# Earlier right-hand sums for the final aggregation product, held in on-chip buffers left over from the score phase

A Trainium2 kernel in Tile, reviewed for correctness before it was run.

## The reference

~~~python
import numpy as np
import jax
import jax.numpy as jnp
def _softmax(x, axis=-1):
    return jax.nn.softmax(x, axis=axis)
def _gelu(x):
    return jax.nn.gelu(x, approximate=True)
def _silu(x):
    return jax.nn.silu(x)
def _sigmoid(x):
    return jax.nn.sigmoid(x)
def _layernorm(x, axis=-1, eps=1e-5):
    m = jnp.mean(x, axis=axis, keepdims=True)
    v = jnp.var(x, axis=axis, keepdims=True)
    return (x - m) / jnp.sqrt(v + eps)
def _scatter_add(tgt, idx, src, axis=0):
    return tgt.at[idx].add(src)
def _segment_sum(src, seg, n):
    return jax.ops.segment_sum(src, seg, n)
kernel_name = 'mk_adj_resnorm_d2_adj_512_050c91'
def setup_inputs(seed: int = 0):
    np.random.seed(seed)
    _w = jnp.asarray
    def _rec_inputs():
        import jax
        import jax.numpy as jnp
        _gk = jax.random.key(seed)
        x = -0.0002928 + 1 * jax.random.normal(jax.random.fold_in(_gk, 1), (3327, 512), jnp.float32)
        _a = jax.random.bernoulli(jax.random.fold_in(_gk, 2), 0.00961827, (3327, 3327))
        _af = _a.astype(jnp.float32)
        adj = _af
        return x, adj
    x, adj = _rec_inputs()
    def _L0_gnn_setup():
        import jax, jax.numpy as jnp
        import numpy as np
        N = 8192
        D = 512
        L = 2
        NEG_SLOPE = 0.01
        def _gat_layer(x, W, adj):
            proj = x @ W
            Wh, Ws = jnp.split(proj, 2, axis=-1)
            scores = Wh @ Ws.T
            a = jax.nn.softmax(scores, axis=-1) * adj
            out = a @ Wh
            out = out + x
            return jax.nn.leaky_relu(out, NEG_SLOPE)
        key = jax.random.key(seed)
        k1, k2, k3 = jax.random.split(key, 3)
        inputs = jax.random.normal(k1, (N, D), dtype=jnp.float32)
        adj = jax.random.randint(k2, (N, N), 0, 2).astype(jnp.float32)
        W_stack = jax.random.normal(k3, (L, D, 2 * D), dtype=jnp.float32) * (1.0 / np.sqrt(D))
        return {'inputs': inputs, 'adj': adj, 'W_stack': W_stack}
    _L0_gnn_all = _L0_gnn_setup()
    _L0_gnn_in = {k: v for k, v in _L0_gnn_all.items() if k in ('W_stack', )}
    del _L0_gnn_all
    def _L1_gnn_setup():
        import jax, jax.numpy as jnp
        import numpy as np
        def _bin_sign(v):
            return jnp.sign(v)
        def _bin_sign_z(v):
            return jnp.maximum(jnp.sign(v), 0.0)
        key = jax.random.key(seed)
        k1, k2, k3 = jax.random.split(key, 3)
        N, D_IN, D_OUT = (8192, 512, 512)
        x = jax.random.normal(k1, (N, D_IN), dtype=jnp.float32)
        support = jax.random.uniform(k2, (N, N), dtype=jnp.float32)
        weight = jax.random.normal(k3, (D_OUT, D_IN), dtype=jnp.float32)
        return {'x': x, 'support': support, 'weight': weight}
    _L1_gnn_all = _L1_gnn_setup()
    _L1_gnn_in = {k: v for k, v in _L1_gnn_all.items() if k in ('weight', )}
    del _L1_gnn_all
    return {
        "x": x,
        "adj": adj,
        "L0_gnn_W_stack": _L0_gnn_in["W_stack"],
        "L1_gnn_weight": _L1_gnn_in["weight"],
    }
def reference(x, adj, L0_gnn_W_stack, L1_gnn_weight):
    import jax
    import jax.numpy as jnp
    def _L0_gnn_ref(inputs, adj, W_stack):
        import jax, jax.numpy as jnp
        import numpy as np
        N = 8192
        D = 512
        L = 2
        NEG_SLOPE = 0.01
        def _gat_layer(x, W, adj):
            proj = x @ W
            Wh, Ws = jnp.split(proj, 2, axis=-1)
            scores = Wh @ Ws.T
            a = jax.nn.softmax(scores, axis=-1) * adj
            out = a @ Wh
            out = out + x
            return jax.nn.leaky_relu(out, NEG_SLOPE)
        x = inputs
        for l in range(W_stack.shape[0]):
            x = _gat_layer(x, W_stack[l], adj)
        return x
    def _L1_gnn_ref(x, support, weight):
        import jax, jax.numpy as jnp
        import numpy as np
        def _bin_sign(v):
            return jnp.sign(v)
        def _bin_sign_z(v):
            return jnp.maximum(jnp.sign(v), 0.0)
        bw = _bin_sign(weight)
        ba = _bin_sign_z(x)
        xw = ba @ bw.T
        out = support @ xw
        return jax.nn.relu(out)
    x = _layernorm(x + _L0_gnn_ref(x, adj, L0_gnn_W_stack), axis=-1)
    x = _layernorm(x + _L1_gnn_ref(x, adj, L1_gnn_weight), axis=-1)
    return x
_drawn_inputs = setup_inputs
def setup_inputs(seed=0):
    import zlib
    import numpy as np
    out = dict(_drawn_inputs(seed))
    spreads = {}
    factors = {}
    for name, (base, spread) in spreads.items():
        noise = np.random.default_rng([zlib.crc32(name.encode()), seed]).standard_normal(out[name].shape)
        drawn = base * np.exp(spread * noise) if base else spread * noise
        out[name] = jnp.asarray(drawn.astype(out[name].dtype))
    for name, factor in factors.items():
        out[name] = (out[name] * factor).astype(out[name].dtype)
    return out
~~~

## The kernel before

This version passed the check below.

Parts that the change does not touch are left out, as marked.

~~~python
from contextlib import ExitStack
import concourse.bass as bass
import concourse.tile as tile
from concourse import mybir
from concourse.bass import ts
from concourse.masks import make_identity
from concourse._compat import with_exitstack
F32 = mybir.dt.float32
F16 = mybir.dt.float16
F8 = mybir.dt.float8e4
BF16 = mybir.dt.bfloat16
I32 = mybir.dt.int32
AF = mybir.ActivationFunctionType
ALU = mybir.AluOpType
AX = mybir.AxisListType
PSUM = bass.MemoryType.PSUM
P = 128
CT = 4
CW = CT * P
B = 32
HW = CW // 2
NEG_SLOPE = 0.01
EPS = 1e-5
FAR = -1e30
# ... lines 25 to 33 left out
):
    nc = tc.nc
    N, D = x.shape
    L = w_stack.shape[0]
    KD = D // P
    HD = D // 2
    NT = -(-N // P)
    NC = -(-NT // CT)
    NQ = NT // 2
# ... lines 43 to 53 left out
    keep = ctx.enter_context(tc.tile_pool(name="keep", bufs=1))
    ring = ctx.enter_context(tc.tile_pool(name="ring", bufs=2))
    ops = ctx.enter_context(tc.tile_pool(name="ops", bufs=2))
    small = ctx.enter_context(tc.tile_pool(name="small", bufs=4))
    ps_ch = ctx.enter_context(tc.tile_pool(name="ps_ch", bufs=3, space=PSUM))
    ps_acc = ctx.enter_context(tc.tile_pool(name="ps_acc", bufs=4, space=PSUM))
    ps_tr = ctx.enter_context(tc.tile_pool(name="ps_tr", bufs=1, space=PSUM))
    LOOK = 2 * NQ + 4
    SBUFS = LOOK + 3
    def slot(shape, dtype, name):
        return ring.tile(shape, dtype, tag="s", bufs=SBUFS, name=name)
    ident = keep.tile([P, P], F32, name="ident")
    make_identity(nc, ident)
    ident_h = keep.tile([P, P], BF16, name="ident_h")
    nc.vector.tensor_copy(ident_h, ident)
    eps = keep.tile([P, 1], F32, name="eps")
    nc.vector.memset(eps, EPS)
    mv = keep.tile([P, NT, 2], F32, name="mv")
    nc.vector.memset(mv, 1.0)
    rstd = keep.tile([P, NT], F32, name="rstd")
    cnt = keep.tile([P, NQ * NQ], F16, name="cnt")
    nc.vector.memset(cnt, 0.0)
    pad = P - rows(NT - 1)
    there = keep.tile([P, 2], F32, name="there")
    nc.vector.reduce_sum(there[:, 0:1], ident[:, : P - pad], axis=AX.X)
    nc.vector.tensor_scalar(there[:, 1:2], there[:, 0:1], -1.0, -FAR, ALU.add, ALU.mult)
    wh = [keep.tile([P, 3, HD], F32, name=f"wh{q}") for q in range(NQ)]
# ... lines 81 to 119 left out
    def seven(lane, name, multiply, c11, c12, c21, c22):
        pool, tag = lane
        bank, held = {}, {}
        def product(i, b, start):
            if start:
                bank[b] = pool.tile([P, HW], F32, tag=tag, name=f"p{b}_{name}")
# ... lines 126 to 143 left out
    LEFT = dict(zip(range(1, 8), (A11, A12, S4, A22, S1, S2, S3)))
    RIGHT = dict(zip(range(1, 8), (B11, B21, B22, T4, T1, T2, T3)))
    def left_sums(a11, a12, a21, a22, s1, s2, s3, s4, eng=nc.vector, between=lambda: None):
        eng.tensor_tensor(s1, a21, a22, ALU.add)
        eng.tensor_tensor(s2, s1, a11, ALU.subtract)
        between()
        eng.tensor_tensor(s3, a11, a21, ALU.subtract)
        eng.tensor_tensor(s4, a12, s2, ALU.subtract)
    def right_sums(b11, b12, b21, b22, t1, t2, t3, t4):
        nc.vector.tensor_tensor(t1, b12, b11, ALU.subtract)
        nc.vector.tensor_tensor(t2, b22, t1, ALU.subtract)
# ... lines 155 to 164 left out
    w_rows, w_laid, wT, m_of, wsum_of, x_first, keys_first = ({} for _ in range(7))
    def turn_x(xT, a, xt):
        nc.vector.transpose(
            xT[:, :, ts(a, P)].rearrange("p k (r v) -> p r k v", v=B),
            xt.rearrange("p r (u k) -> p r k u", u=B),
        )
    def key_sums(l, q, a, xT, between=lambda: None):
        j1, j2 = ts(2 * a, P), ts(2 * a + 1, P)
        s12 = slot([P, 2, 2, P], F32, f"s12_{l}_{q}")
# ... lines 174 to 187 left out
    def transpose_w(l, h, k, lane):
        pool, tag = lane
        pt = pool.tile([P, D], F32, tag=tag, name=f"pwT_{l}_{h}_{k}")
# ... lines 191 to 213 left out
    def sums_w(l):
        wsum_of[l] = ops.tile([P, 4, 2, HD], F32, tag="gs", name=f"wsum_{l}")
# ... lines 216 to 224 left out
    def product_m(l, lane):
        pm = {}
        def one(d, k):
            if k == 0:
                pool, tag = lane
                pm[d] = pool.tile([P, D], F32, tag=tag, name=f"pm_{l}_{d}")
# ... lines 231 to 236 left out
    def project(l, pre):
# ... lines 238 to 252 left out
        def transpose_first(lane):
            pool, tag = lane
            xTs[0] = pre.tile([P, KD, CW], F32, tag="xT", bufs=2, name=f"xT_{l}_0")
            pts = [pool.tile([P, CW], F32, tag=tag, name=f"pxt_{l}_{k}") for k in range(KD)]
# ... lines 257 to 262 left out
        def transpose_x(c, a):
            if a == 0:
                xTs[c] = pre.tile([P, KD, CW], F32, tag="xT", bufs=2, name=f"xT_{l}_{c}")
# ... lines 266 to 270 left out
        wa = pre.tile([P, KD, D], F32, tag="wa", bufs=1, name=f"wa_{l}")
# ... lines 272 to 285 left out
        m = pre.tile([P, KD, D], F32, tag="m", bufs=1, name=f"m_{l}")
        if l == 0:
            m_of[l] = [m[:, 0:2], m[:, 2:4]]
        msum = pre.tile([P, 4, 2, HD], F32, tag="msum", bufs=1, name=f"msum_{l}")
# ... lines 290 to 293 left out
        ml = left(m[:, 0:2], m[:, 2:4])
        def keys(c, a, between=lambda: None):
            q = c * CT // 2 + a
            of = keys_first.pop((l, q), None) or key_sums(l, q, a, xTs[c], between)
# ... lines 298 to 302 left out
            return of
        def project_values(c, a, lane, between=lambda: None):
            q = c * CT // 2 + a
            of = {}
# ... lines 307 to 324 left out
        def queries(c, lanes):
# ... lines 326 to 333 left out
            if len(halves_of(c)) == 1:
                def one(e):
                    pg = ps_ch.tile([P, HW], F32, tag="ch", name=f"pg_{l}_{c}_{e}")
# ... lines 337 to 342 left out
                return (
                    None, [lambda e=e: one(e) for e in range(KD)] + [lambda: store(B11, B21)], []
                )
            b12 = slot([P, 2, HW], F32, f"b12_{l}_{c}")
# ... lines 347 to 350 left out
            def sums():
                right_sums(xr[B11], lo[:, :, HW:], *(xr[i] for i in (B21, B22, T1, T2, T3, T4)))
            def multiply(et):
                def go(i, bank, start):
                    for k in range(2):
                        nc.tensor.matmul(
                            bank, ml[LEFT[i]][:, k, ts(et, P)], xr[RIGHT[i]][:, k],
                            start=(start and k == 0), stop=(k == 1), skip_group_check=True,
                        )
                return go
            def done():
                store(B11, B21, B22)
                right_sums(gs[B11], b12, *(gs[i] for i in (B21, B22, T1, T2, T3, T4)))
                store(T1, T2, T3, T4)
            one, two = (
# ... lines 366 to 370 left out
        def sums_m():
            of = left(*m_of[l])
            left_sums(
                *(of[i] for i in (A11, A12, A21, A22, S1, S2, S3, S4)),
                eng=nc.gpsimd if l else nc.vector,
            )
            if l > 0:
# ... lines 378 to 380 left out
        def prepare(c):
            start, *chains[c] = queries(c, (ch_lane, ch_lane if c else acc_lane))
            if start:
                start()
        if l == 0:
            first = project_values(0, 0, ch_lane, lambda: (parts[0](), parts[1]()))
            second = project_values(0, 1, ch_lane)
            first.pop(0)()
            for do in parts[2:]:
                do()
            turns = [lambda k=k: transpose_w(l, 0, k, tr_lane) for k in range(KD)]
            turns += [second.pop(0), lambda: None]
            turns += [lambda k=k: transpose_w(l, 1, k, tr_lane) for k in range(KD)]
            for do in first + second[:2]:
                do()
                turns.pop(0)()
# ... lines 397 to 400 left out
            sums_m()
        else:
            first, second = (
                project_values(0, a, lane) for a, lane in enumerate((ch_lane, acc_lane))
            )
            sums_m()
            weave(first, second, [lambda: prepare(0)])
        for c in range(NC):
            turns = []
            if c + 1 < NC:
                turns = [
                    lambda a=a: transpose_x(c + 1, a) for a in range(len(tiles_of(c + 1)))
                ]
                pairs_of[c + 1] = project_values(c + 1, 0, acc_lane)
                turns += [pairs_of[c + 1].pop(0), lambda: prepare(c + 1)]
            turns = rest + turns
            rest = [chains[c][1].pop()] if chains[c][1] else []
            if c + 2 < NC:
                load_x(c + 2)
            if c == 0:
                weave(*chains[c], turns)
            else:
                one, two = chains[c]
                pairs = pairs_of[c]
                for a in range(1, len(tiles_of(c)) // 2):
                    pairs += project_values(c, a, acc_lane)
                rest.append(pairs.pop())
# ... lines 428 to 431 left out
    def binary_weight(k, wt):
        neg = ring.tile([P, D], BF16, tag="xr", name=f"neg_w_{k}")
        nc.vector.tensor_scalar(neg, wt, 0.0, None, ALU.is_lt)
        sg = keep.tile([P, D], BF16, name=f"bw_{k}")
        nc.vector.scalar_tensor_tensor(sg, wt, 0.0, neg, ALU.is_gt, ALU.subtract)
        bw.append(sg)
    def attention(l, att):
# ... lines 439 to 443 left out
        WS = 3
        def load_gs(c, i, n=1):
            if i == 0:
                gs[c] = ops.tile([P, 7, 2, HW], F32, tag="gs", bufs=2, name=f"gs_{l}_{c}")
            if i <= (T3 if len(halves_of(c)) == 2 else B21):
                nc.sync.dma_start(out=gs[c][:, i : i + n], in_=gs_d[l][c][:, i : i + n])
        def load_xs(c, q):
            if len(halves_of(c)) == 2:
                groups = (S1, 4), (A22, 3)
            else:
                groups = (A11, 4),
            for i, (a, n) in enumerate(groups):
                t = ops.tile([P, 4 - i, 2, P], F32, tag=f"xs{i}", name=f"xs{i}_{l}_{c}_{q}")
# ... lines 457 to 459 left out
        def product(c, q, bank, a, b, start):
            if start:
                ch[bank] = ps_ch.tile([P, HW], F32, tag="ch", name=f"p{bank}_{l}_{c}_{q}")
            for k in range(2):
                nc.tensor.matmul(
                    ch[bank], xs[c, q, a][:, k], gs[c][:, b, k],
                    start=(start and k == 0), stop=(k == 1), skip_group_check=True,
                )
        def scores(c, q, s):
# ... lines 469 to 474 left out
            def copied(name, bank):
                ch[name] = att.tile([P, HW], F32, tag=name, bufs=1, name=f"{name}_{l}_{c}_{q}")
                nc.scalar.copy(ch[name], ch[bank])
            def z1():
                product(c, q, "Z", A11, B11, True)
                copied("p1", "Z")
            def x2():
                product(c, q, "X", A12, B21, True)
            def add11():
                nc.vector.tensor_tensor(c11, ch["X"], ch["p1"], ALU.add)
            def z6():
                product(c, q, "Z", S2, T2, False)
                copied("u2", "Z")
            def y5():
                product(c, q, "Y", S1, T1, True)
                copied("p5", "Y")
            def z7():
                product(c, q, "Z", S3, T3, False)
                copied("u3", "Z")
            def add22():
                nc.vector.tensor_tensor(c22, ch["p5"], ch["u3"], ALU.add)
            def y3():
                product(c, q, "Y", S4, B22, False)
            def add12():
                nc.vector.tensor_tensor(c12, ch["Y"], ch["u2"], ALU.add)
            def z4():
                product(c, q, "Z", A22, T4, False)
# ... lines 502 to 506 left out
            def maximum(i):
                t = sc[i, q]
                if q == NQ - 1 and pad:
                    nc.vector.tensor_scalar(
                        t[:, 1], t[:, 1], there[:, 0:1], there[:, 1:2], ALU.mult, ALU.add
                    )
                if q == 1:
                    top[i] = att.tile([P, 2, HW], F32, tag=f"top{i % 2}", bufs=1,
# ... lines 515 to 518 left out
            if s == 1:
                after.append((-0.05, lambda: maximum(mine[0])))
                if q == NQ - 1:
                    after.extend(column_max(mine[0]))
                    for i in mine[1:]:
                        for n, (_, do) in zip((2, 2, 3, 4), column_max(i)):
                            early.setdefault(v + n, []).append((0.68, do))
            if len(mine) == 1:
                return [(0.2, lambda: direct(s, 0)), (0.6, lambda: direct(s, 1))]
            if s == 0:
                return [(0.06, z1), (0.31, x2), (0.45, add11), (0.56, z6), (0.81, y5)]
            return [
                (0.02, z7), (0.2, add22), (0.35, y3), (0.5, add12), (0.68, z4),
                (0.62, lambda: maximum(mine[-1])),
            ]
        def column_max(g):
            w = HW // B
            part = small.tile([P, w], F32, tag="mxq", bufs=1, name=f"mxq_{l}_{g}")
            quad = small.tile([P, P // B, w], F32, tag="mx4", bufs=1, name=f"mx4_{l}_{g}")
            whole = small.tile([P, w], F32, tag="mx", bufs=1, name=f"mx_{l}_{g}")
# ... lines 539 to 546 left out
            def across():
                for a in range(P // B):
                    nc.vector.tensor_copy(quad[:B, a], part[ts(a, B)])
                nc.vector.reduce_max(
                    whole[:B], quad[:B].rearrange("p a r -> p r a"), axis=AX.X
                )
                for a in range(1, P // B):
                    nc.vector.tensor_copy(whole[ts(a, B)], whole[:B])
            def back():
                off[g] = att.tile([P, 1, HW], F32, tag=f"off{g % 2}", bufs=1,
# ... lines 557 to 564 left out
        def load_adj(g, q):
            i0, n = half_cols(g)
            at = att.tile([P, 2, HW], F32, tag="adj", bufs=4, name=f"adj_{l}_{g}_{q}")
# ... lines 568 to 593 left out
        def exponential(g, q):
            if q == 0:
                total[g] = att.tile([P, 2, HW], F32, tag="total", name=f"total_{l}_{g}")
# ... lines 597 to 609 left out
        def halved_sums(g, q):
            at = adj[g, q]
            t = adj[g, q, "b"] = att.tile(
                [P, 7, P], F8, tag="adj_b", bufs=3, name=f"ab_{l}_{g}_{q}"
            )
            a11, a21, a12, a22 = (at[:, k, ts(i, P)] for k in range(2) for i in range(2))
            s1, s2, s3, s4 = (t[:, i] for i in range(3, 7))
            for to, a, b, op in (
# ... lines 618 to 629 left out
        def sums(g, q, s):
            t = att.tile([P, 3, P], F32, tag="as", bufs=3, name=f"as_{l}_{g}_{q}")
# ... lines 632 to 638 left out
        def load_ws(g, q):
            t = att.tile([P, 4, HD], F32, tag="ws", bufs=WS, name=f"ws_{l}_{g}_{q}")
            nc.sync.dma_start(out=t, in_=ws_d[l][q])
            ws[g, q] = t
        def values(g, q):
            sc.pop((g, q))
            a = asum.pop((g, q))
            t = ws.pop((g, q))
            w = wh[q]
            b = w[:, 0], w[:, 1], t[:, 1], t[:, 2], t[:, 0], w[:, 2], t[:, 3]
            if q == 0:
                acc[g] = [
                    ps_acc.tile([P, 2, HD], F32, tag="acc", name=f"acc_{l}_{g}_{i}")
                    for i in range(4)
                ]
            def one(i):
                nc.tensor.matmul(
                    acc[g][i // 2][:, i % 2], a[i], b[i],
                    start=(q == 0 and i % 2 == 0), stop=(q == NQ - 1), skip_group_check=True,
                )
            got = [((i + 0.5) / 7, lambda i=i: one(i)) for i in range(7)]
# ... lines 660 to 665 left out
        def take_out(g, i):
            def s(name):
                out_[name] = att.tile([P, HD], F32, tag=f"o{name}", bufs=1,
                                      name=f"o{name}_{l}_{g}")
                return out_[name]
            if i == 1:
                out_[g] = [
                    ring.tile([P, D], F32, tag="h", name=f"h_{l}_{t}") for t in half_tiles(g)
                ]
            lo, hi = (out_.get(g) or (None, None))
            if i == 1:
                nc.scalar.copy(s("p1"), acc[g][0][:, 0])
                nc.vector.tensor_tensor(lo[:, :HD], acc[g][0][:, 1], out_["p1"], ALU.add)
            elif i == 3:
                nc.vector.tensor_tensor(s("u2"), acc[g][1][:, 0], out_["p1"], ALU.add)
                nc.vector.tensor_tensor(s("u3"), acc[g][1][:, 1], out_["u2"], ALU.add)
            elif i == 5:
                c12 = lo[:, HD:]
                nc.vector.tensor_tensor(c12, acc[g][2][:, 0], out_["u2"], ALU.add)
                nc.vector.tensor_tensor(hi[:, HD:], acc[g][2][:, 0], out_["u3"], ALU.add)
                nc.vector.tensor_tensor(c12, acc[g][2][:, 1], c12, ALU.add)
            elif i == 6:
                nc.vector.tensor_tensor(hi[:, :HD], acc[g][3][:, 0], out_["u3"], ALU.add)
        def finish(g):
            sm = total[g][:, 0]
            nc.gpsimd.tensor_tensor(sm, sm, total[g][:, 1], ALU.add)
            pz = ps_tr.tile([P, 2, P], F32, tag="tr", name=f"pz_{l}_{g}")
            rz = small.tile([P, 2], F32, tag="rz", name=f"rz_{l}_{g}")
# ... lines 694 to 696 left out
            def norm():
                for i in range(2):
                    nc.tensor.transpose(pz[:, i], sm[:, ts(i, P)], ident)
                nc.vector.reduce_sum(rz, pz, axis=AX.X)
                nc.vector.reciprocal(rz, rz)
            def fetch(i):
                t = mine[i]
                span = slice(t * P, t * P + rows(t))
                for name, src in (("xres", x1_d), ("x0", x)) if last else (("xres", x),):
                    xr = ring.tile([P, D], F32, tag="xr", name=f"{name}_{l}_{t}")
                    load_rows(nc.sync, xr, src[span, :], rows(t))
                    held[i, name] = xr
            def residual(i):
# ... lines 710 to 718 left out
                if last:
                    nc.vector.tensor_tensor(hh[:r], hh[:r], held[i, "x0"][:r], ALU.add)
                load_rows(nc.gpsimd, h_d[span, :] if last else x1_d[span, :], hh, r)
            def sign(i):
                t, hh = mine[i], hs[i]
                r = rows(t)
                st = small.tile([P, 6], F32, tag="bn", name=f"bn_{t}")
                nc.vector.bn_stats(st[:r], hh[:r])
                nc.vector.bn_aggr(mv[:r, t, :], st[:r])
                ba = held[i] = att.tile([P, D], BF16, tag="ba", bufs=1, name=f"ba_{t}")
                nc.vector.tensor_scalar(ba[:r], hh[:r], mv[:r, t, 0:1], None, ALU.is_gt)
                if g < NQ - 2:
                    nc.gpsimd.dma_start(out=ba_d[t], in_=ba)
            def lay(i):
                bt = held[i] = ring.tile([P, P // B, P], BF16, tag="xr", name=f"bt_{mine[i]}")
                load_laid(nc.sync, bt, ba_d[mine[i]], P)
            def turn(i):
                r = rows(mine[i])
                if g < NQ - 2:
                    bt = held[i]
                    held[i] = att.tile([P, KD, P], BF16, tag="baT", bufs=1,
# ... lines 740 to 746 left out
                pt = ps_tr.tile([P, KD, P], BF16, tag="tr", name=f"pbt_{mine[i]}")
                for k in range(KD):
                    nc.tensor.transpose(pt[:, k, :r], by_tile[:r, k], ident_h[:r, :r])
                held[i] = att.tile([P, KD, P], BF16, tag="baT", bufs=1, name=f"baT_{mine[i]}")
                nc.scalar.copy(held[i][:, :, :r], pt[:, :, :r])
            def linear(i):
                t = mine[i]
                r = rows(t)
                pw = ps_tr.tile([P, D], F32, tag="tr", name=f"pxw_{t}")
# ... lines 756 to 762 left out
                xh = att.tile([P, D], F16, tag="ba", bufs=1, name=f"xwh_{t}")
                nc.scalar.copy(xh[:r], pw[:r])
                load_rows(nc.gpsimd, xw_d[t], xh, r)
            fetch(0)
            if not last:
                return [norm, lambda: residual(0), lambda: fetch(1), lambda: None,
                        lambda: residual(1)]
            free = [] if g == NQ - 1 else [lambda: None]
            if g < NQ - 2:
                return [
                    norm, lambda: residual(0), lambda: sign(0), lambda: lay(0), lambda: None,
                    lambda: (turn(0), fetch(1)), lambda: linear(0), lambda: residual(1),
                    lambda: sign(1), lambda: lay(1), lambda: None, lambda: turn(1),
                    lambda: linear(1),
                ]
            return [
                *(free if g == NQ - 2 else []), norm, lambda: residual(0), lambda: (sign(0), fetch(1)), *free,
                lambda: turn(0), lambda: linear(0), lambda: residual(1), lambda: sign(1), *free,
                lambda: turn(1), lambda: linear(1),
            ]
        if last:
            wts = {}
            def load_weight(k):
                wts[k] = ring.tile([P, D], F32, tag="h", name=f"wT_{k}")
# ... lines 787 to 790 left out
        else:
            end = len(ahead) - LOOK
            parts = []
            for i in range(2 * KD):
                h, t = divmod(i, KD)
                early[end - 14 + i] = [(0.9, lambda h=h, t=t: load_w_laid(l + 1, h, t))]
                early.setdefault(end - 6 + i, []).append(
                    (0.75, lambda h=h, t=t: turn_w(l + 1, h, t))
                )
            def begin_m():
                m_of[l + 1] = [
                    ops.tile([P, 2, D], F32, tag="xs0", name=f"m{e}_{l + 1}") for e in range(2)
                ]
            early[end + 3] = [(0.9, lambda: load_w(l + 1, 0))]
            n = len(steps) - end - 3
            early[end + 2] = [(0.2, begin_m)]
            for i, do in enumerate(product_m(l + 1, ch_lane)):
# ... lines 808 to 811 left out
            def turn_first(a):
                if a == 0:
                    x_first[l + 1] = ops.tile([P, KD, CW], F32, tag="gs", name=f"xT_{l + 1}_0")
                turn_x(x_first[l + 1], a, laid.pop(0))
            def load_first(a):
                laid.append(slot([P, P // B, P], F32, f"xr_{l + 1}_{a}"))
                load_laid(nc.sync, laid[-1], x1_d[ts(a, P), :], P)
            def keys_of_first(a):
                keys_first[l + 1, a] = key_sums(l + 1, a, a, x_first[l + 1])
            laid, n = [], len(steps)
            for a in range(CT):
                early.setdefault(n - 9 + a, []).append((0.9, lambda a=a: load_first(a)))
# ... lines 824 to 826 left out
            for i in range(4):
                early.setdefault(end + 7 + i, []).append((0.65, lambda: parts.pop(0)()))
        first = NQ * (NQ - 3) - 4
        mine = [i for i, e in enumerate(steps) if e[1] % L == l]
        late = [i for i in mine if i >= first][::-1]
        alone = list(range(11 - LOOK, -2, 2))
        room = [i for i, e in enumerate(steps[:first]) if e[1] % L != l and 3 <= e[1] < 10]
        places = alone + [
            room[n * len(room) // (len(late) - len(alone))] for n in range(len(late) - len(alone))
        ]
        blocks = {i: steps[i] for i in mine if i < first}
        blocks.update({i: steps[j] for i, j in zip(places, late)})
        later, after = [], []
        first_products = NQ * NQ - EARLY
        for v in range(-LOOK - 4, len(steps)):
            u = v + LOOK
            if 0 <= v + WS - 1 < len(steps):
                load_ws(*steps[v + WS - 1])
            if 0 <= v + 4 < len(steps):
                load_adj(*steps[v + 4])
            if v + 4 in blocks and (v + 4 < 0 or blocks[v + 4] != steps[v + 4]):
                load_adj(*blocks[v + 4])
            if 0 <= u + 2 < len(ahead):
                c, q, h = ahead[u + 2]
                if h == 0:
                    load_xs(c, q)
            if u == -4:
                load_gs(0, 0, 7)
            c, i = divmod(u - 7, 2 * NQ)
            if 0 <= c < NC - 1 and i % 2 == 0 and i // 2 < 7:
                load_gs(c + 1, i // 2)
            work, after = after, []
            if 0 <= v + 3 < len(steps):
                s3 = steps[v + 3]
                work += [(0.0, lambda: shift(*s3)), (0.12, lambda: exponential(*s3))]
            if 0 <= v + 2 < len(steps):
                s2 = steps[v + 2]
                work += [(0.01, lambda: running(*s2)), (0.4, lambda: masked(*s2))]
            if v + 2 in blocks:
                of = blocks[v + 2]
                work += [
                    (0.6, lambda: halved_sums(*of)), (0.62, lambda: exact(*of)),
                    (0.61, lambda: halved(*of)),
                ]
                after.append((0.5, lambda of=of: keep_blocks(*of)))
            if later:
                work += [(0.7, later.pop(0))]
            if 0 <= u < len(ahead):
                work += scores(*ahead[u])
            if v >= 0:
                work += values(*steps[v])
            work += early.get(v, [])
            if last and 0 <= v - first_products < EARLY:
                p = v - first_products
                work += [(0.5, lambda i=i: aggregate(0, 0, p, i)) for i in BANKS[0]]
            for _, do in sorted(work, key=lambda e: e[0]):
                do()
            if v >= 0 and steps[v][1] == NQ - 1:
                later += finish(steps[v][0])
            if last:
                load_products(v)
        if not last:
            for do in later:
                do()
            return
        fill = [
            (g, b, p, i) for g, b in ((0, 1), (0, 2), (1, 0), (1, 1), (1, 2), (1, 3))
            for p in range(EARLY) for i in BANKS[b]
        ]
        for e, (n, do) in enumerate(zip((4, 16, 44, 8, 10, 12, 12, 8, 7), later)):
            do()
            if e == 6:
                product_sums(EARLY)
            for e in fill[:n]:
                aggregate(*e)
            fill = fill[n:]
        for e in fill:
            aggregate(*e)
        finale(att)
    JL = 2
    NS = -(-NQ // JL)
    EARLY = NQ - 2
    XH = NT // 2
    BANKS = (0, 1), (2, 3), (4, 5), (6,)
    BLOCKS = 0, 1, 4, 5, 3, 6, 2
    xw, xw_tiles, xt, ah, po = {}, [], {}, {}, {}
    def load_products(v):
        first = NQ * (NQ - 3), NQ * NQ - 16
        if v in first:
            xh = ops.tile([P, XH, D], F16, tag="gs", name=f"xw_{len(xw_tiles)}")
            xw_tiles.append(xh)
            for a in range(XH):
                xw[len(xw)] = xh[:, a]
        if v == first[1] and rows(NT - 1) < P:
            nc.gpsimd.memset(xw[NT - 1], 0.0)
        for t in range(2 * NQ - 4):
            g, i = divmod(t, 2)
            made = (g + 1) * NQ - 1 + (7, 13)[i]
            if v == max(made + 3, first[t // XH] + t % XH):
                nc.sync.dma_start(out=xw[t], in_=xw_d[t])
        p = v - NQ * (NQ - 1) - 2
        if 0 <= p < EARLY:
            product_sums(p)
        n = v - NQ * NQ + 3 * NS
        if 0 <= n < 3 * NS:
            load_aggregate(*divmod(n, NS))
    def product_sums(p):
        x1, x2 = xw[2 * p], xw[2 * p + 1]
        xt[p] = wh[p].bitcast(F16).rearrange("p a n -> p (a n)")[:, : 4 * HD].rearrange(
            "p (i n) -> p i n", i=4
        )
        right_sums(x1[:, :HD], x1[:, HD:], x2[:, :HD], x2[:, HD:], *(xt[p][:, i] for i in range(4)))
    def load_aggregate(g, s):
        n = min(JL, NQ - s * JL)
        t = slot([P, JL, 7, P], F8, f"ahl_{g}_{s}")
        nc.sync.dma_start(out=t[:, :n], in_=adj_d[g][:, s * JL : s * JL + n])
        for p in range(n):
            ah[g, s * JL + p] = t[:, p]
    def aggregate(g, b, p, i):
        if p == 0 and (i == BANKS[b][0] or (g, i) == (NQ - 1, 5)):
            pool, tag = (ps_acc, "acc") if g % 2 else (ps_ch, "ch") if b < 3 else (ps_tr, "tr")
            if g == NQ - 1 and i == 5:
                (pool, tag), b = (ps_acc, "acc"), 4
            po[g, b] = pool.tile([P, 2, HD], F32, tag=tag, name=f"agg_{g}_{b}")
        x1, x2, t = xw[2 * p], xw[2 * p + 1], xt.get(p)
        if i < 2:
            of = (x1, x2)[i][:, :HD]
        else:
            of = (t[:, 1], t[:, 2], t[:, 0], x2[:, HD:], t[:, 3])[i - 2]
        own = (g, i) == (NQ - 1, 5)
        nc.tensor.matmul(
            po[g, 4 if own else b][:, i % 2], ah[g, p][:, BLOCKS[i]], of,
            start=(p == 0 and (own or i % 2 == 0)), stop=(p == NQ - 1), skip_group_check=True,
        )
    def finale(att):
        g0 = NQ - 1
        c_of, h_of, tmp, out_of = {}, {}, {}, {}
        nmean = small.tile([P, NT], F32, tag="nmean", bufs=1, name="nmean")
        bad = small.tile([P, 1], F32, tag="bad", bufs=1, name="bad")
        flag = small.tile([1, 1], F32, tag="flag", bufs=1, name="flag")
        flag_i = small.tile([1, 1], I32, tag="flag_i", bufs=1, name="flag_i")
        def constants():
            nc.scalar.activation(rstd, mv[:, :, 1], AF.Sqrt, bias=eps)
            nc.vector.reciprocal(rstd, rstd)
            nc.vector.tensor_scalar(nmean, mv[:, :, 0], -1.0, None, ALU.mult)
        def load_h(g):
            for t in half_tiles(g):
                h = h_of[t] = att.tile([P, D], F32, tag="adj", bufs=4, name=f"ho_{t}")
                load_rows(nc.sync, h, h_d[t * P : t * P + rows(t), :], rows(t))
        def standard(t):
            h = h_of[t][: rows(t)]
            r = rows(t)
            nc.scalar.activation(h, h, AF.Identity, bias=nmean[:r, t : t + 1])
            nc.scalar.activation(h, h, AF.Identity, scale=rstd[:r, t : t + 1])
        def take_out(g, b):
            def s(name):
                tmp[name] = att.tile([P, HD], F32, tag=f"o{name}", bufs=1, name=f"a{name}_{g}")
                return tmp[name]
            if b == 0:
                c_of[g] = [ring.tile([P, D], F32, tag="h", name=f"c_{t}") for t in half_tiles(g)]
            lo, hi = c_of[g]
            k = po[g, b]
            if b == 0:
                nc.scalar.copy(s("p1"), k[:, 0])
                nc.vector.tensor_tensor(lo[:, :HD], k[:, 1], tmp["p1"], ALU.add)
            elif b == 1:
                nc.vector.tensor_tensor(s("u2"), k[:, 0], tmp["p1"], ALU.add)
                nc.vector.tensor_tensor(s("u3"), k[:, 1], tmp["u2"], ALU.add)
            elif b == 2:
                c12 = lo[:, HD:]
                nc.vector.tensor_tensor(c12, k[:, 0], tmp["u2"], ALU.add)
                nc.vector.tensor_tensor(c12, k[:, 1], c12, ALU.add)
                nc.vector.tensor_tensor(hi[:, HD:], k[:, 0], tmp["u3"], ALU.add)
            else:
                nc.vector.tensor_tensor(hi[:, :HD], k[:, 0], tmp["u3"], ALU.add)
        def moments(t, c, tag=""):
            r = rows(t)
            h = h_of[t][:r]
            nc.vector.scalar_tensor_tensor(h, c[:r], 0.0, h, ALU.max, ALU.add)
            st = small.tile([P, 6], F32, tag="bn", name=f"bo{tag}_{t}")
            nc.vector.bn_stats(st[:r], h)
            m2 = small.tile([P, 2], F32, tag="mv2", name=f"mo{tag}_{t}")
            nc.vector.bn_aggr(m2[:r], st[:r])
            rs = small.tile([P, 1], F32, tag="rs", name=f"rs{tag}_{t}")
# ... lines 1011 to 1019 left out
        def check():
            pb = ps_tr.tile([1, P], F32, tag="tr", name="pbad")
            nc.tensor.transpose(pb, bad, ident)
            nc.vector.reduce_max(flag, pb, axis=AX.X)
            nc.vector.tensor_copy(flag_i, flag)
        product_sums(NQ - 1)
        constants()
        load_h(0)
        for g in range(NQ):
            todo = [
                (b, p, i) for b in range(4) for p in range(NQ) for i in BANKS[b]
                if g > 1 or (g, b) == (0, 3) or p >= EARLY
            ]
            if g == NQ - 1:
# ... lines 1034 to 1036 left out
            work = [
                ((n + 0.5) / len(todo), lambda e=e: aggregate(g, *e))
                for n, e in enumerate(todo)
            ]
            done = {b: (n + 1) / len(todo) for n, (b, p, i) in enumerate(todo)}
            t1, t2 = half_tiles(g)
            if g + 3 < NQ:
# ... lines 1044 to 1060 left out
            if g > 0:
                u1, u2 = half_tiles(g - 1)
                work += [
                    (0.05, lambda: take_out(g - 1, 3)),
                    (0.12 if g == NQ - 1 else 0.08, lambda: scaled(u1, nc.gpsimd)),
                    (0.1, lambda: moments(u2, c_of[g - 1][1])),
                    (0.2, lambda: scaled(u2, nc.gpsimd)),
                ]
            for _, do in sorted(work, key=lambda e: e[0]):
                do()
        inexact = nc.values_load(flag_i[0:1, 0:1], min_val=0, max_val=2 * CW)
        with tc.If(inexact < 1) as cmp:
            t1, t2 = half_tiles(g0)
            lo, hi = 0, 1
            st = small.tile([P, 2, 6], F32, tag="be", bufs=1, name="be")
            def half(side):
                h = h_of[t1][:, ts(side, HD)]
                nc.vector.scalar_tensor_tensor(
                    h, c_of[g0][0][:, ts(side, HD)], 0.0, h, ALU.max, ALU.add
                )
                nc.vector.bn_stats(st[:, side], h)
            def both():
                m2 = small.tile([P, 2], F32, tag="mv2", name="me")
                nc.vector.bn_aggr(m2, st)
                rs = small.tile([P, 1], F32, tag="rs", name="re")
# ... lines 1086 to 1090 left out
            c1, c2 = c_of[g0]
            nc.vector.tensor_tensor(c2[:, :HD], po[g0, 3][:, 0], tmp["u3"], ALU.add)
            nc.vector.tensor_tensor(c2[:, HD:], po[g0, 2][:, 0], tmp["u3"], ALU.add)
            moments(t2, c2, "e")
            nc.vector.tensor_tensor(c1[:, HD:], po[g0, 2][:, 0], tmp["u2"], ALU.add)
            r = rows(t2)
            m2, rs = out_of[t2]
            nm = small.tile([P, 1], F32, tag="nm", bufs=1, name="nm")
            nc.vector.tensor_scalar(nm[:r], m2[:r, 0:1], -1.0, None, ALU.mult)
            nc.vector.reciprocal(rs[:r], rs[:r])
            h = h_of[t2][:r]
# ... lines 1102 to 1108 left out
        with cmp.Else():
            for t in range(NT):
                r = rows(t)
                pf = ps_acc.tile([P, D], F32, tag="acc", name=f"aggf_{t}")
# ... lines 1113 to 1124 left out
                h = h_of[t] = att.tile([P, D], F32, tag="adj", bufs=4, name=f"hf_{t}")
# ... lines 1126 to 1129 left out
    for l in range(L):
        with tc.tile_pool(name=f"pre{l}", bufs=1, reuse_waits="tile") as pre:
            with tc.manual_schedule():
                project(l, pre)
        with tc.tile_pool(name=f"att{l}", bufs=2, reuse_waits="tile") as att:
            with tc.manual_schedule():
                attention(l, att)
_OUTS = [((3327, 512), "float32")]
def kernel(**inputs):
# ... lines 1139 to 1151 left out
    for name, a in laid.items():
        a = _np.ascontiguousarray(a)
        arrays[f"in_{name}_dram"] = a
        args.append(nc.dram_tensor(f"in_{name}_dram", a.shape, _mybir.dt.from_np(a.dtype), kind="ExternalInput").ap())
    for i, (shape, dtype) in enumerate(_OUTS):
        dt = _mybir.dt.from_np(_np.dtype(dtype))
        args.append(nc.dram_tensor(f"out_{i}_dram", shape, dt, kind="ExternalOutput").ap())
# ... lines 1159 to 1163 left out
~~~

## The change

The final layer's aggregation is a seven-product block multiply that needs four combined F16 tiles per pair of `xw` tiles. Until now these went into the memory of `wh[p]`, so they could not start until the last group had finished with `wh[p]`, and the vector work piled up at the end. This version computes the first `SOON = 5` pairs earlier, two steps apart, as soon as the first half of `xw` has been loaded. Their results go into the `xs1`, `top1`, `p1`, `u2`, `p5` and `u3` buffers, which the score products have stopped using by then.

~~~diff
--- before.py
+++ after.py
@@ -883,9 +883,9 @@
                 do()
             if v >= 0 and steps[v][1] == NQ - 1:
                 later += finish(steps[v][0])
             if last:
-                load_products(v)
+                load_products(v, att)
         if not last:
             for do in later:
                 do()
             return
@@ -904,14 +904,15 @@
             aggregate(*e)
         finale(att)
     JL = 2
     NS = -(-NQ // JL)
+    SOON = 5
     EARLY = NQ - 2
     XH = NT // 2
     BANKS = (0, 1), (2, 3), (4, 5), (6,)
     BLOCKS = 0, 1, 4, 5, 3, 6, 2
     xw, xw_tiles, xt, ah, po = {}, [], {}, {}, {}
-    def load_products(v):
+    def load_products(v, att):
         first = NQ * (NQ - 3), NQ * NQ - 16
         if v in first:
             xh = ops.tile([P, XH, D], F16, tag="gs", name=f"xw_{len(xw_tiles)}")
             xw_tiles.append(xh)
@@ -924,19 +925,31 @@
             made = (g + 1) * NQ - 1 + (7, 13)[i]
             if v == max(made + 3, first[t // XH] + t % XH):
                 nc.sync.dma_start(out=xw[t], in_=xw_d[t])
         p = v - NQ * (NQ - 1) - 2
-        if 0 <= p < EARLY:
+        if SOON <= p < EARLY:
             product_sums(p)
+        p, odd = divmod(v - first[0] - XH, 2)
+        if 0 <= p < SOON and not odd:
+            product_sums(p, att)
         n = v - NQ * NQ + 3 * NS
         if 0 <= n < 3 * NS:
             load_aggregate(*divmod(n, NS))
-    def product_sums(p):
+    def product_sums(p, att=None):
         x1, x2 = xw[2 * p], xw[2 * p + 1]
-        xt[p] = wh[p].bitcast(F16).rearrange("p a n -> p (a n)")[:, : 4 * HD].rearrange(
-            "p (i n) -> p i n", i=4
-        )
-        right_sums(x1[:, :HD], x1[:, HD:], x2[:, :HD], x2[:, HD:], *(xt[p][:, i] for i in range(4)))
+        if p < SOON:
+            tags = (("xs1",), ("xs1",), ("top1",), ("p1", "u2"), ("p5", "u3"))[p]
+            n = 4 // len(tags)
+            xt[p] = []
+            for tag in tags:
+                pool = ops if tag == "xs1" else att
+                t = pool.tile([P, n, HD], F16, tag=tag, bufs=2 if tag == "xs1" else 1,
+                              name=f"xsum_{p}_{tag}")
+                xt[p] += [t[:, i] for i in range(n)]
+        else:
+            t = wh[p].bitcast(F16).rearrange("p a n -> p (a n)")
+            xt[p] = [t[:, ts(i, HD)] for i in range(4)]
+        right_sums(x1[:, :HD], x1[:, HD:], x2[:, :HD], x2[:, HD:], *xt[p])
     def load_aggregate(g, s):
         n = min(JL, NQ - s * JL)
         t = slot([P, JL, 7, P], F8, f"ahl_{g}_{s}")
         nc.sync.dma_start(out=t[:, :n], in_=adj_d[g][:, s * JL : s * JL + n])
@@ -951,9 +964,9 @@
         x1, x2, t = xw[2 * p], xw[2 * p + 1], xt.get(p)
         if i < 2:
             of = (x1, x2)[i][:, :HD]
         else:
-            of = (t[:, 1], t[:, 2], t[:, 0], x2[:, HD:], t[:, 3])[i - 2]
+            of = (t[1], t[2], t[0], x2[:, HD:], t[3])[i - 2]
         own = (g, i) == (NQ - 1, 5)
         nc.tensor.matmul(
             po[g, 4 if own else b][:, i % 2], ah[g, p][:, BLOCKS[i]], of,
             start=(p == 0 and (own or i % 2 == 0)), stop=(p == NQ - 1), skip_group_check=True,
~~~

## The check

The check is the build for the chip, then a run in the instruction-level simulator with its race detector on. The run must end, and the outputs must be finite and agree with the reference within bounds. The ways it can end:

A. it passes
B. a data race: two accesses to the same memory (SBUF, PSUM or DRAM) that nothing orders, a PSUM bank conflict among them
C. a semaphore race: a wait that different increments can meet, or an increment or clear that is not ordered with a wait and can change what the wait sees
D. deadlock or hang: instructions wait on each other for ever, whether the build finds the cycle, the simulator stops, or the run times out
E. NaN or inf turns up in an output or on the way
F. wrong values: finite, but they differ from the reference by more than the check allows
G. a read of memory that was never written or still holds another tile's data, or an access out of bounds
H. the build refuses the kernel: no space, an operand or instruction that the hardware rules do not allow, or a check of the builder such as low-precision accumulation
I. the chip stops the program with an error

## The review, before the run

**Sizes.** N = 3327 gives NT = 26, NC = 7, NQ = 13 and XH = 13. `steps` and `ahead` each hold 169 entries, and LOOK = 30. Chunk 6 has two tiles, so it has one half.

**Borrowed slots, the main risk.** Each new tile lives until the end of the finale. A slot of its tag must therefore be idle before the first write and never be needed by a later tile of that tag.
- The new writes come at `v - first[0] - XH` = 0, 2, 4, 6, 8, which is v = 143, 145, 147, 149, 151.
- Scores for chunk 5 end at u = 155, so v = 125. Chunk 6 ends at u = 168, so v = 138.
- `p1`, `u2`, `p5` and `u3` come from `copied`, called in the two-half steps. A one-half chunk returns only `direct(...)`, so their last owners finish near v = 125. The new owners come at 149 and 151.
- `xs1` is loaded only when `len(halves_of(c)) == 2`, because chunk 6 takes `groups = (A11, 4),`. Its last reads are at v = 125. Two slots serve p = 0 and p = 1.
- `top1` belongs to odd halves. The last is half 11, whose `column_max` runs through `early` at most four steps after v = 125. Half 12 uses `top0`, which is not borrowed.
- The visible finale allocates `adj`, `h` and `o{name}` tags. `op1`, `ou2` and `ou3` are different tags from `p1`, `u2` and `u3`.

Every old accessor precedes the new write in program order, so the slot wait cannot point forward and form a cycle. Tile orders the write after the PE, ACT or DVE reads.

**Sizes of the slots.** The new `[P, 4, HD]` F16 tile is 2048 bytes per partition. `top1` has 2048 and `xs1` has 3072. The `[P, 2, HD]` tile is 1024 bytes, equal to `p1`. Buffer counts match the old ones (2 for `xs1`, 1 for the rest), so no SBUF is added.

**Inputs.** For t up to 12 the load step is `max(made + 3, 130 + t)`. For t = 9, `made + 3` is 80, so 139 wins. Pairs 0 to 4 read `xw[0]` to `xw[9]`, all issued by v = 139. Tile tracks the DMA completion for the DVE read. The `gs` slot behind `xw` and the DRAM writes of `xw_d` are as before.

**Coverage.** p = 0..4 run early. `SOON <= p < EARLY` gives p = 5..10 at v = 163..168. `product_sums(EARLY)` gives 11 and the finale gives 12. Only the first group passes `att`, and only that branch uses it. At v < 143 `divmod` gives negative p, which is rejected.

**Remaining `wh` reuse.** `wh[p]` is last read at v = 156 + p and overwritten at 158 + p for p = 5..10. `wh[0..4]` are no longer overwritten. The slice `t[:, ts(i, HD)]` covers the same bytes as the old rearrange.

**Consumers.** `xt[p]` is now a list, and `aggregate` indexes `t[1], t[2], t[0], t[3]` in the old order. The early `BANKS[0]` aggregates use only i = 0 and 1, so a missing `xt` entry does no harm. The fill starts after the loop, when pairs 0 to 10 exist.

**Uninitialised reads.** `right_sums` writes four full [128, 256] views and every one is a whole tile slice.

**Numerics.** Inputs, order and F16 output are unchanged. `xw` is an integer of magnitude at most 512, and the sums are at most 2048, still exact in F16.

**PSUM and engine rules.** No bank assignment or start flag changes. The DVE operands all start at partition 0, so the mixed-quadrant hazard in the Trainium skill's "VectorE: DVE Perf Modes" does not arise.

**Least trusted place:** the `tags` tuple. It assumes no hidden line in the late attention steps or the finale allocates one of those tags while `xt` is live. Such a reuse would most likely show as a slot deadlock at build. The visible code gives no sign of one.

Chances: A 89%, B 2%, C 1%, D 3%, E 0.5%, F 1.5%, G 1.5%, H 1%, I 0.5%.

Forecast: A

## The result

The version passed the check. It also gave the right result on a Trainium2 chip.

## An earlier try

An earlier version of this change deadlocked:

~~~text
DeadlockException: Deadlock detected!
Tile xsum_2_19202 (needed by I-19203, InstTensorTensor from kernel.py::153) is waiting for a slot of tag 'xs0' of pool 'ops' (bufs=2); all of that tag's slots are held by xs0_1_6_12_19170, xsum_0_19064.
If the tiles on a line above must be live at the same time, raise bufs= for their tag or give some of them another tag.
  line 1169, in kernel: with _tile.TileContext(nc) as tc:
~~~

From that version to this one:

~~~diff
--- before.py
+++ after.py
@@ -878,19 +878,19 @@
             work += early.get(v, [])
             if last and 0 <= v - first_products < EARLY:
                 p = v - first_products
                 work += [(0.5, lambda i=i: aggregate(0, 0, p, i)) for i in BANKS[0]]
             for _, do in sorted(work, key=lambda e: e[0]):
                 do()
             if v >= 0 and steps[v][1] == NQ - 1:
                 later += finish(steps[v][0])
             if last:
-                load_products(v)
+                load_products(v, att)
         if not last:
             for do in later:
                 do()
             return
         fill = [
             (g, b, p, i) for g, b in ((0, 1), (0, 2), (1, 0), (1, 1), (1, 2), (1, 3))
             for p in range(EARLY) for i in BANKS[b]
         ]
         for e, (n, do) in enumerate(zip((4, 16, 44, 8, 10, 12, 12, 8, 7), later)):
@@ -899,76 +899,79 @@
                 product_sums(EARLY)
             for e in fill[:n]:
                 aggregate(*e)
             fill = fill[n:]
         for e in fill:
             aggregate(*e)
         finale(att)
     JL = 2
     NS = -(-NQ // JL)
+    SOON = 5
     EARLY = NQ - 2
     XH = NT // 2
     BANKS = (0, 1), (2, 3), (4, 5), (6,)
     BLOCKS = 0, 1, 4, 5, 3, 6, 2
-    xw, xw_tiles, xt, ah, po, room = {}, [], {}, {}, {}, {}
-    def load_products(v):
+    xw, xw_tiles, xt, ah, po = {}, [], {}, {}, {}
+    def load_products(v, att):
         first = NQ * (NQ - 3), NQ * NQ - 16
         if v in first:
             xh = ops.tile([P, XH, D], F16, tag="gs", name=f"xw_{len(xw_tiles)}")
             xw_tiles.append(xh)
             for a in range(XH):
                 xw[len(xw)] = xh[:, a]
         if v == first[1] and rows(NT - 1) < P:
             nc.gpsimd.memset(xw[NT - 1], 0.0)
         for t in range(2 * NQ - 4):
             g, i = divmod(t, 2)
             made = (g + 1) * NQ - 1 + (7, 13)[i]
             if v == max(made + 3, first[t // XH] + t % XH):
                 nc.sync.dma_start(out=xw[t], in_=xw_d[t])
         p = v - NQ * (NQ - 1) - 2
-        if XH // 2 <= p < EARLY:
+        if SOON <= p < EARLY:
             product_sums(p)
-        p, odd = divmod(v - first[0] - XH - 1, 2)
-        if 0 <= p < XH // 2 and not odd:
-            product_sums(p)
+        p, odd = divmod(v - first[0] - XH, 2)
+        if 0 <= p < SOON and not odd:
+            product_sums(p, att)
         n = v - NQ * NQ + 3 * NS
         if 0 <= n < 3 * NS:
             load_aggregate(*divmod(n, NS))
-    def product_sums(p):
+    def product_sums(p, att=None):
         x1, x2 = xw[2 * p], xw[2 * p + 1]
-        if p < 4:
-            if p % 2 == 0:
-                room[0] = ops.tile([P, 2, 4, HD], F16, tag="xs0", name=f"xsum_{p}")
-            xt[p] = room[0][:, p % 2]
-        elif p < XH // 2:
-            xt[p] = ops.tile([P, 4, HD], F16, tag="xs1", name=f"xsum_{p}")
+        if p < SOON:
+            tags = (("xs1",), ("xs1",), ("top1",), ("p1", "u2"), ("p5", "u3"))[p]
+            n = 4 // len(tags)
+            xt[p] = []
+            for tag in tags:
+                pool = ops if tag == "xs1" else att
+                t = pool.tile([P, n, HD], F16, tag=tag, bufs=2 if tag == "xs1" else 1,
+                              name=f"xsum_{p}_{tag}")
+                xt[p] += [t[:, i] for i in range(n)]
         else:
-            xt[p] = wh[p].bitcast(F16).rearrange("p a n -> p (a n)")[:, : 4 * HD].rearrange(
-                "p (i n) -> p i n", i=4
-            )
-        right_sums(x1[:, :HD], x1[:, HD:], x2[:, :HD], x2[:, HD:], *(xt[p][:, i] for i in range(4)))
+            t = wh[p].bitcast(F16).rearrange("p a n -> p (a n)")
+            xt[p] = [t[:, ts(i, HD)] for i in range(4)]
+        right_sums(x1[:, :HD], x1[:, HD:], x2[:, :HD], x2[:, HD:], *xt[p])
     def load_aggregate(g, s):
         n = min(JL, NQ - s * JL)
         t = slot([P, JL, 7, P], F8, f"ahl_{g}_{s}")
         nc.sync.dma_start(out=t[:, :n], in_=adj_d[g][:, s * JL : s * JL + n])
         for p in range(n):
             ah[g, s * JL + p] = t[:, p]
     def aggregate(g, b, p, i):
         if p == 0 and (i == BANKS[b][0] or (g, i) == (NQ - 1, 5)):
             pool, tag = (ps_acc, "acc") if g % 2 else (ps_ch, "ch") if b < 3 else (ps_tr, "tr")
             if g == NQ - 1 and i == 5:
                 (pool, tag), b = (ps_acc, "acc"), 4
             po[g, b] = pool.tile([P, 2, HD], F32, tag=tag, name=f"agg_{g}_{b}")
         x1, x2, t = xw[2 * p], xw[2 * p + 1], xt.get(p)
         if i < 2:
             of = (x1, x2)[i][:, :HD]
         else:
-            of = (t[:, 1], t[:, 2], t[:, 0], x2[:, HD:], t[:, 3])[i - 2]
+            of = (t[1], t[2], t[0], x2[:, HD:], t[3])[i - 2]
         own = (g, i) == (NQ - 1, 5)
         nc.tensor.matmul(
             po[g, 4 if own else b][:, i % 2], ah[g, p][:, BLOCKS[i]], of,
             start=(p == 0 and (own or i % 2 == 0)), stop=(p == NQ - 1), skip_group_check=True,
         )
     def finale(att):
         g0 = NQ - 1
         c_of, h_of, tmp, out_of = {}, {}, {}, {}
         nmean = small.tile([P, NT], F32, tag="nmean", bufs=1, name="nmean")
~~~

## Why

The change holds because every borrowed slot has had its last old reader, in code order, before the new tile's first write. The earlier try broke this rule, and the build refused it.

**Trip numbers.** NQ is 13 and LOOK is 30. A chunk with two halves takes 26 steps of `ahead`, so chunk 5 ends at u = 155, v = 125. Chunk 6 has one half, but its maximum sits under `if s == 1:`, so it too needs two steps per q. That gives 182 entries, and chunk 6 ends at u = 181, v = 151. The list itself is left out. `first = NQ * (NQ - 3), NQ * NQ - 16` gives 130 and 153, which fits two `gs` slots freed after 125 and after 151.

**The earlier try.** `xsum_0` took an `xs0` slot at v = 144 and `xsum_2` asked for one at v = 148. The tile `xs0_1_6_12` is for index 180, so `load_xs` makes it at v = 148, near the start of that trip. The tile numbers 19064, 19170 and 19202 run in the same order.

In code order:
- The first write of `xsum_0` is at v = 144.
- The load of `xs0_1_6_12` is at v = 148.
- The first write of `xsum_2` is at the end of that trip.
- The reads of `xs0_1_6_12` come at v = 150 and 151.
- The tensor engine's reads of `xsum_0` come after the loop.

So `xsum_2`, on the vector engine, waited for two holders whose last readers both come later. Under `tc.manual_schedule()` the vector work behind it presumably had to wait too. The tensor engine would then need some of that work before it reached its reads. Which instruction closes the cycle is not shown, since `direct` is left out and `sums` is shown only in part.

**The new tags.** The writes fall at v = 143, 145, 147, 149 and 151, the first four while chunk 6 is still running and the last at the end of its final trip, so idleness depends on what a one-half chunk uses.
- `xs1`: chunk 6 loads only `groups = (A11, 4),`, so the last `xs1` reads are by v = 125. Two slots serve pairs 0 and 1.
- `top1`: it belongs to odd halves, the last being 11. Its column maximum is placed at most four trips after v = 125. Half 12 uses `top0`.
- `p1`, `u2`, `p5`, `u3`: these come from `copied`, which in the visible lines only the two-half steps call.

The new tiles live to the end, and no visible line allocates these tags again. The finale's similarly named tags are `op1`, `ou2` and `ou3`, which are different tags.

**Sizes and data.** A four-sum tile is 2048 bytes per partition, against 3072 in `xs1` and 2048 in `top1`. A two-sum tile and a `p1` slot are both 1024. `xw[9]` is loaded at v = 139, before pair 0 starts. Tile orders each load before the vector read. The inputs are integers up to 512 in magnitude and the sums stay within 2048, so F16 is exact.

**The rest of `wh`.** `values` last reads `wh[p]` at v = 156 + p, and pairs 5 to 10 overwrite it at 158 + p.

**Slips that would break it.** Naming `top0` in place of `top1` would put a write at v = 147 ahead of half 12's last reads, the same pattern as the earlier try (not run). Holding pairs on `xs0`, two to a tile, is what the earlier try did with pairs 0 to 3, and that did fail.

**Not settled.** The length of `ahead` is inferred. No run isolates a single tag, and no timing shows whether the earlier start helps.

## On a chip

The stated result includes a right answer on a Trainium2 chip, so correctness there does not rest on the simulator alone. One hazard that could matter on silicon, two vector inputs starting in different quadrants (the Trainium skill's "VectorE: DVE Perf Modes"), is absent from the changed vector work, since the operands of the sums start at partition 0. Speed on the chip is not shown.

## The review in hindsight

The forecast was right. The deciding step was the per-tag check: "`xs1` is loaded only when `len(halves_of(c)) == 2`", with the matching points for `copied` and for `top1` on odd halves. Those rest on chunk 5 ending at v = 125, which is correct.

There is a real flaw in the counting. The review says "`steps` and `ahead` each hold 169 entries" and "Chunk 6 ends at u = 168, so v = 138". It assumed that a one-half chunk takes one step per q. The code shown argues against that: `maximum(mine[0])` is called only under `if s == 1:`, and `direct(s, 0)` takes s as an argument. With two steps per q, chunk 6 ends at v = 151, so all but the last of the borrowed tags are written during score work and not after it.

The slip did not alter the verdict, because chunk 6 uses none of these tags in the visible lines. On the same count, though, `xs0` would have seemed free at v = 144, and the earlier try, which deadlocked, would have looked safe.

## What to carry to other kernels

When a long-lived tile borrows a slot of a tag from an earlier phase, find the last reader of the tile that holds that slot and check that it comes before the new first write in code order. Count the trips of the last, odd-sized chunk from the conditions inside its steps, since that chunk may run as many steps as a full one while using fewer tags. Asking for every slot of a tag that chunk still loads, to hold to the end, is unsafe, as the `xs0` deadlock shows. For a tag that chunk does not touch, check also that no later line allocates it and that the new tile fits its slot.
